# A change to a kernel

A Trainium2 kernel in raw Bass. Each change is traced through the code before it is run; then its result is given, and at the end why.

## The inputs

From the reference program:

~~~python
kernel_name = 'mk_gps_d2_gnn_r8_1a3e74'
~~~

The reference program's inputs, by name, type and shape:

~~~text
x: float32 [6250, 256]
src: int32 [200000]
dst: int32 [200000]
edge_weight: float32 [200000]
L0_gnn_Wq: float32 [256, 25]
L0_gnn_bq: float32 [25]
L0_gnn_Wk: float32 [256, 25]
L0_gnn_bk: float32 [25]
L0_mix_Wqkv: float32 [768, 256]
L0_mix_ln1_g: float32 [256]
L0_mix_ln1_b: float32 [256]
L0_mix_W1: float32 [256, 256]
L0_mix_b1: float32 [256]
L0_mix_W2: float32 [256, 256]
L0_mix_b2: float32 [256]
L0_mix_ln2_g: float32 [256]
L0_mix_ln2_b: float32 [256]
L0_ffn_attention_mask: float32 [8, 1, 1, 512]
L0_ffn_wr: float32 [256, 1]
L0_ffn_br: float32 [1]
L0_ffn_w1: float32 [256, 1024]
L0_ffn_b1: float32 [1024]
L0_ffn_w2: float32 [1024, 256]
L0_ffn_b2: float32 [256]
L1_gnn_W: float32 [256, 256]
L1_gnn_b: float32 [256]
L1_mix_Wq: float32 [256, 256]
L1_mix_Wk: float32 [256, 256]
L1_mix_Wv: float32 [256, 256]
L1_mix_Wm: float32 [256, 256]
L1_mix_W1: float32 [512, 512]
L1_mix_W2: float32 [512, 256]
L1_mix_g1: float32 [256]
L1_mix_b1: float32 [256]
L1_mix_g2: float32 [256]
L1_mix_b2: float32 [256]
L1_ffn_Wr: float32 [256, 8]
L1_ffn_br: float32 [8]
L1_ffn_W1: float32 [8, 256, 512]
L1_ffn_b1: float32 [8, 512]
L1_ffn_W2: float32 [8, 512, 256]
L1_ffn_b2: float32 [8, 256]
L1_ffn_gamma: float32 [256]
L1_ffn_beta: float32 [256]
~~~

## The kernel

This version passes the check below. Parts that the changes do not touch are left out, as marked.

~~~python
import concourse.bass as bass
from concourse import mybir
from contextlib import ExitStack
import numpy as np
F32 = mybir.dt.float32
I32 = mybir.dt.int32
BF16 = mybir.dt.bfloat16
U16 = mybir.dt.uint16
ALU = mybir.AluOpType
ACT = mybir.ActivationFunctionType
AX = mybir.AxisListType
P = 128
N, D, E = 6250, 256, 200000
KF = D // P
B = 125
NB = N // B
CH = 2
NC = NB // CH
TOK = CH * B
SUB = 4
G = P * SUB
NG = -(-E // G)
EP = NG * G
EC = EP // P
NS = NG + NB - 1
RING = 8
LAG = 4
AHEAD = 6
RW = 3
SMALL = 25
HEADS, HD = 8, 32
HH = P // HD
LN_EPS, ATT_EPS = 1e-5, 1e-6
TOPK = N // 2 - 1
SLOT = 17
# ... lines 36 to 42 stand in the diff
    def __init__(self, eng, sem):
        self.eng, self.sem, self.base, self.n = eng, sem, 0, 0
    def __call__(self, ins):
        ins.then_inc(self.sem, 1)
        self.n += 1
        self.eng.wait_ge(self.sem, self.base + self.n)
    def mark(self, ins):
        ins.then_inc(self.sem, 1)
        self.n += 1
    def all(self):
        self.eng.wait_ge(self.sem, self.base + self.n)
def settle(pool, cell, settled, before):
    pool.wait_ge(settled, before)
    pool.tensor_tensor(cell, cell, cell, ALU.add).then_inc(settled, 1)
class loop:
    def __init__(self, eng, times, steps=None, per=0):
        self.eng, self.times, self.steps, self.per = eng, times, steps, per
    def __enter__(self):
        self.f = self.eng.Fori(0, self.times)
        t = self.f.__enter__()
        if self.steps:
            s = self.steps
            self.before = s.base + s.n
            s.base, s.n = self.before + t * self.per, 0
        return t
    def __exit__(self, *a):
        if self.steps and a[0] is None:
            s = self.steps
            assert s.n == self.per, (s.n, self.per)
            s.base, s.n = self.before + self.times * self.per, 0
        return self.f.__exit__(*a)
def gps_kernel(nc, A, out):
    ctx = ExitStack()
    phase_sems = []
    def sem(name):
        held = nc.semaphore(name)
        phase_sems.append((held, held.__enter__()))
        return phase_sems[-1][1]
    def pool_dma_sem(name):
        return ctx.enter_context(nc.semaphore(name))
    def end_phase():
        with nc.Block() as block:
            @block.sync
            def _(sp):
                for _, s in phase_sems:
                    sp.sem_clear(s)
        while phase_sems:
            phase_sems.pop()[0].__exit__(None, None, None)
    def sb(c, name, shape, dt=F32):
        return c.enter_context(nc.sbuf_tensor(name, shape, dt))
    def pb(c, name, shape=(P, 512), dt=F32):
        return c.enter_context(nc.psum_tensor(name, list(shape), dt))
    def one(ap):
        return ap.rearrange("p a n -> p (a n)")
    def rows(dram):
        return dram.rearrange("(b p) d -> p b d", p=B)
    table0 = nc.dram_tensor("table0", [N, D + SMALL], F32).ap()
    table1 = nc.dram_tensor("table1", [N, D], F32).ap()
    spill_rec = [nc.dram_tensor(f"spill_rec{i}", [P, EC, RW], F32).ap() for i in range(2)]
    spill_pos = [nc.dram_tensor(f"spill_pos{i}", [P, EC], I32).ap() for i in range(2)]
    rec_d = [nc.dram_tensor(f"records{i}", [EP, RW], F32).ap() for i in range(2)]
    with ctx:
        ident = sb(ctx, "ident", [P, P])
        ones = sb(ctx, "ones", [P, P])
        lower = sb(ctx, "lower", [P, P])
        iota_n = sb(ctx, "iota_n", [P, B])
        iota_p = sb(ctx, "iota_p", [P, 1])
        eps = sb(ctx, "eps", [P, 1])
        ident16 = sb(ctx, "ident16", [P, P], BF16)
        cell = sb(ctx, "cell", [1, 1], I32)
        slot_pos = sb(ctx, "slot_pos", [P, 2, SLOT], I32)
        slot_rec = sb(ctx, "slot_rec", [P, 2, SLOT, RW])
        sent = [pool_dma_sem(f"sent{h}") for h in range(2)]
        sent_unsorted = [pool_dma_sem(f"sent_unsorted{h}") for h in range(2)]
        step_blk = [sb(ctx, f"step_blk{i}", [1, NS], I32) for i in range(2)]
        step_grp = [sb(ctx, f"step_grp{i}", [1, NS], I32) for i in range(2)]
        first_step = [sb(ctx, f"first_step{i}", [1, NG + 1], I32) for i in range(2)]
        step_node = [sb(ctx, f"step_node{i}", [P, NS]) for i in range(2)]
        X = sb(ctx, "X", [B, NB, D])
        room = sb(ctx, "room", [P, NB, D])
# ... lines 123 to 140 left out
        def own_room(p, n, after=False):
# ... lines 142 to 148 left out
        class Places:
            def __init__(self, dve, steps, blk, base, pos, posi, first, n, origin, scratch):
                self.dve, self.st, self.n = dve, steps, n
                self.cols, self.at = slice(first, first + n), slice(first - origin, first - origin + n)
# ... lines 153 to 192 left out
        def sort_edges():
            names = ("dst", "src")
            with ExitStack() as c:
# ... lines 196 to 202 left out
                mv_first = Turns("head", HEAD_TURNS)
# ... lines 204 to 232 left out
                with nc.Block() as block:
                    @block.sync
                    def _(sp):
# ... lines 236 to 248 left out
                        mv_first.sp(sp, 0, HEAD_TURNS)
# ... lines 250 to 281 left out
                    def _(dve):
# ... lines 283 to 359 left out
                        with dve.If(dve.value_load(fallen[0:1, 0:1], min_val=0, max_val=EP) > 0):
                            st(dve.memset(scan[:, :], 1.0))
                            for first in range(0, EC, WIDE):
                                every = Places(dve, st, blkd, base_d, scan, blki, first, min(WIDE, EC - first), 0, scratch)
# ... lines 364 to 380 left out
                turns = EC // (2 * SLOT)
# ... lines 382 to 395 left out
        class Mover:
# ... lines 397 to 402 left out
            def sp(self, sp):
                m = SLOT
# ... lines 405 to 411 left out
            def pool(self, pool):
                m = SLOT
# ... lines 414 to 426 left out
        class Turns:
            def __init__(self, name, turns):
# ... lines 429 to 431 left out
                moved[0] += 2 * SLOT * turns
            def sp(self, sp, first, n):
                def turn(i):
                    for h in range(2):
                        at = self.at + first * 2 * SLOT + h * SLOT
                        cols = bass.ds(i * (2 * SLOT) + at, SLOT)
                        if not (isinstance(i, int) and self.at + first == 0):
                            sp.wait_ge(sent[h], i * (16 * SLOT) + 8 * (self.at + first * 2 * SLOT))
                        sp.dma_start(slot_rec[:, h, :, :], spill_rec[1][:, cols, :]).then_inc(self.filled[h], 16)
                        sp.dma_start(slot_pos[:, h, :], spill_pos[1][:, cols]).then_inc(self.filled[h], 16)
                if self.at + first == 0:
                    turn(0)
                    first, n = 1, n - 1
# ... lines 445 to 447 left out
            def pool(self, pool):
                with loop(pool, self.turns) as i:
                    for h in range(2):
                        pool.wait_ge(self.filled[h], i * 32 + 32)
                        settle(pool, cell[0:1, 0:1], self.settled, i * 2 + h)
                        for j in range(SLOT):
# ... lines 454 to 456 left out
                for h in range(2):
                    pool.wait_ge(sent[h], 8 * (self.at + 2 * SLOT * self.turns))
        class Rsqrt:
# ... lines 460 to 466 left out
            def moments(self, dve, st, first, rows_of):
                for b in range(CH):
                    st.mark(dve.bn_stats(self.stats[:, first + b, :], rows_of[b]))
                st.all()
                for b in range(CH):
                    st.mark(dve.bn_aggr(self.mv[:, first + b, :], self.stats[:, first + b, :]))
# ... lines 473 to 534 left out
        def first_layer(edge, turns, batches):
            with ExitStack() as c:
# ... lines 537 to 567 left out
                with nc.Block() as block:
                    @block.sync
                    def _(sp):
                        done = 0
                        for i, (first, n, before) in enumerate(batches):
# ... lines 573 to 576 left out
                            sp.dma_start(spill_pos[1][:, first:first + n], posi[:, first:first + n]).then_inc(spilled, 16)
# ... lines 578 to 677 left out
                    def _(act):
# ... lines 679 to 700 left out
                        for k in range(NC):
# ... lines 702 to 716 left out
                            act.activation(edge["kT"][:, k * CH:(k + 1) * CH, :], psKT[0:SMALL, 0:TOK].rearrange("p (b n) -> p b n", b=CH),
# ... lines 718 to 750 left out
                    def _(dve):
# ... lines 752 to 776 left out
                        places = [Places(dve, steps, blkf, base, pos, posi, first, n, 0, scratch) for first, n, _ in batches]
# ... lines 778 to 794 left out
                        st.mark(dve.tensor_reduce(edge["m"][:, :], k_all[:, :, :], AX.X, ALU.add))
                        st.mark(dve.memset(edge["l"][:, :], 1.0))
# ... lines 797 to 843 left out
        def second_layer(edge_l, turns, batches):
            BITS = 16
            with ExitStack() as c:
# ... lines 847 to 932 left out
                with nc.Block() as block:
                    @block.sync
                    def _(sp):
                        done = 0
                        for i, (first, n, before) in enumerate(batches):
# ... lines 938 to 941 left out
                            sp.dma_start(spill_pos[1][:, first:first + n], posi[:, first - first_col:first - first_col + n]).then_inc(stored, 16)
# ... lines 943 to 1178 left out
                    def _(dve):
# ... lines 1180 to 1259 left out
                        for first, n, _ in batches:
                            p = Places(dve, steps, blkf, base, pos, posi, first, n, first_col, scratch)
# ... lines 1262 to 1405 left out
        def transposed(c, name, srcs):
# ... lines 1407 to 1423 left out
            def pe_chunks(pe, first, second):
                def chunk(k, end):
                    pe.wait_ge(xT_done, k * n_src + n_src)
                    first(k)
# ... lines 1428 to 1448 left out
        def mlp(name, srcs, experts, width, func, per, final, setup=None, extra=(), store=None):
            nk, nf = KF * len(srcs), width // P
            with ExitStack() as c:
# ... lines 1452 to 1466 left out
                with nc.Block() as block:
# ... lines 1468 to 1480 left out
                    def _(pe):
                        pe.wait_ge(loaded, n_loads)
                        def first(k):
# ... lines 1484 to 1501 left out
                        pe_chunks(pe, first, second)
# ... lines 1503 to 1593 left out
        def edge_softmax(edge):
            name, W = "gat", D + SMALL
            kT, m, l = edge["kT"], edge["m"], edge["l"]
# ... lines 1597 to 1851 left out
                lg, ex, rw, sc, top = (sb(c, f"{name}_{x}", [1, n_e]) for x in ("lg", "ex", "rw", "sc", "top"))
                mx, sm = sb(c, name + "_mx", [1, 1]), sb(c, name + "_sm", [1, 1])
                ps, ps2, ps3 = pb(c, name + "_ps"), pb(c, name + "_ps2"), pb(c, name + "_ps3")
                loaded, own, col_done, mean_mm, mT_done, lg_mm, to_exp, exp_done, w_done, w_mm = (
                    sem(f"{name}_{x}") for x in ("loaded", "own", "col", "mean_mm", "mT", "lg_mm", "to_exp", "exp", "w", "w_mm"))
                with nc.Block() as block:
                    @block.sync
                    def _(sp):
                        sp.dma_start(wr[:, :, :], A["L1_ffn_Wr"]).then_inc(loaded, 16)
                        sp.dma_start(br[:, :], A["L1_ffn_br"]).then_inc(loaded, 16)
                    @block.tensor
                    def _(pe):
                        pe.wait_ge(col_done, 1)
                        for f in range(KF):
                            last = pe.matmul(ps[:, f:f + 1], colsum[:, f * P:(f + 1) * P], ones[0:B, 0:1], start=True, stop=True)
                        last.then_inc(mean_mm, 1)
                        pe.wait_ge(mT_done, 1)
                        pe.wait_ge(loaded, 32)
                        for f in range(KF):
                            last = pe.matmul(ps2[0:1, 0:n_e], mT[:, f:f + 1], wr[:, f, :], start=(f == 0), stop=(f == KF - 1))
                        last.then_inc(lg_mm, 1)
                        pe.wait_ge(w_done, 1)
                        pe.matmul(ps3[0:B, 0:2], ones[0:1, 0:B], lg[:, 0:2], start=True, stop=True).then_inc(w_mm, 1)
                    @block.scalar
                    def _(act):
                        for i in range(3):
                            act.wait_ge(to_exp, i + 1)
                            k = n_e if i < 2 else 2
                            act.activation(ex[:, 0:k], lg[:, 0:k], ACT.Exp).then_inc(exp_done, 1)
                    @block.vector
                    def _(dve):
                        st = Steps(dve, own)
                        dve.tensor_reduce(colsum[:, :], XN[0:B, :, :].rearrange("p b d -> p d b"), AX.X, ALU.add).then_inc(col_done, 1)
                        dve.wait_ge(mean_mm, 1)
                        dve.tensor_scalar(mT[:, :], ps[:, 0:KF], 1.0 / N, None, ALU.mult).then_inc(mT_done, 1)
                        dve.wait_ge(lg_mm, 1)
                        dve.wait_ge(loaded, 32)
                        st(dve.tensor_tensor(lg[:, :], ps2[0:1, 0:n_e], br[:, :], ALU.add))
                        def softmax(i, k, dst):
                            st(dve.tensor_reduce(mx[:, :], lg[:, 0:k], AX.X, ALU.max))
                            dve.tensor_scalar(lg[:, 0:k], lg[:, 0:k], mx[:, 0:1], None, ALU.subtract).then_inc(to_exp, 1)
                            dve.wait_ge(exp_done, i + 1)
                            st(dve.tensor_reduce(sm[:, :], ex[:, 0:k], AX.X, ALU.add))
                            st(dve.reciprocal(sm[:, :], sm[:, :]))
                            st(dve.tensor_scalar(dst, ex[:, 0:k], sm[:, 0:1], None, ALU.mult))
                        softmax(0, n_e, rw[:, :])
                        st(dve.tensor_scalar(sc[:, :], rw[:, :], float(N), cap, ALU.mult, ALU.max))
                        st(dve.reciprocal(sc[:, :], sc[:, :]))
                        st(dve.tensor_scalar(sc[:, :], sc[:, :], cap, None, ALU.mult))
                        st(dve.tensor_tensor(lg[:, :], rw[:, :], sc[:, :], ALU.mult))
                        softmax(1, n_e, rw[:, :])
                        st(dve.max(top[:, :], rw[:, :]))
                        st(dve.max_index(topi[:, :], top[:, :], rw[:, :]))
                        st(dve.tensor_copy(lg[:, 0:2], top[:, 0:2]))
                        softmax(2, 2, rw[:, 0:2])
                        dve.tensor_copy(lg[:, 0:2], rw[:, 0:2]).then_inc(w_done, 1)
                        dve.wait_ge(w_mm, 1)
                        dve.tensor_copy(topw[:, :], ps3[0:B, 0:2])
        sort_edges()
        end_phase()
        XN = sb(ctx, "XN", [P, NB, D])
        def blk(k, b):
            return bass.ds(k * CH + b, 1)
        def scaled(dve, st, norm, dst, src_of, gain, offset, freed=None):
            for b in range(CH):
                last = dve.scalar_tensor_tensor(dst[:, b, :], src_of(b), norm.mean(b), gain[:, :], ALU.subtract, ALU.mult)
                if b < CH - 1 or freed is None:
                    st.mark(last)
            if freed is not None:
                last.then_inc(freed[0], 1)
                dve.wait_ge(freed[0], freed[1])
            st.all()
            for b in range(CH):
                st.mark(dve.scalar_tensor_tensor(dst[:, b, :], dst[:, b, :], norm.rstd(b), offset[:, :], ALU.mult, ALU.add))
            st.all()
        edge = {"m": sb(ctx, "edge_m", [B, NB]), "l": sb(ctx, "edge_l", [B, NB])}
        with ExitStack() as c0:
            edge["kT"] = sb(c0, "edge_kT", [SMALL, NB, B])
            first_layer(edge, FIRST_TURNS, [(HEAD_COLS, 408, HEAD_COLS // (2 * SLOT) - HEAD_TURNS), (HEAD_COLS + 408, 204, 16)])
            end_phase()
# ... lines 1932 to 1938 stand in the diff
        end_phase()
        layer_norm("ln_h", X, XN)
        end_phase()
        topi = sb(ctx, "topi", [1, 8], mybir.dt.uint32)
        topw = sb(ctx, "topw", [B, 2])
        route_experts(topi, topw)
        end_phase()
        bb = sb(ctx, "expert_bias", [B, D])
        held = {}
        def expert(name, shape):
            def load(sp, e):
                if e not in held:
                    held[e] = sp.value_load(topi[0:1, e:e + 1], min_val=0, max_val=7)
                return shape(A[name][bass.ds(held[e], 1)])
            return load
        def both_biases(dve, st, b2, held):
            st(dve.tensor_scalar(bb[:, :], b2[0][:, :], topw[:, 0:1], None, ALU.mult))
            st(dve.scalar_tensor_tensor(bb[:, :], b2[1][:, :], topw[:, 1:2], bb[:, :], ALU.mult, ALU.add))
        def mixed(dve, st, k, ys, b2, tmp, fin, norm, held):
            st(dve.scalar_tensor_tensor(tmp[:, :, :], ys[0], topw[:, 0:1], XN[0:B, bass.ds(k * CH, CH), :], ALU.mult, ALU.add))
            dve.scalar_tensor_tensor(tmp[:, :, :], ys[1], topw[:, 1:2], tmp[:, :, :], ALU.mult, ALU.add).then_inc(fin, 1)
            dve.wait_ge(fin, k + 1)
            st(dve.tensor_tensor(tmp[:, :, :], tmp[:, :, :], bb[:, :].unsqueeze(1).broadcast_to([B, CH, D]), ALU.add))
            norm.of(dve, st, lambda b: tmp[:, b, :])
            scaled(dve, st, norm, tmp, lambda b: tmp[:, b, :], held[0], held[1])
            x = X[:, bass.ds(k * CH, CH), :]
            return dve.tensor_tensor(x, x, tmp[:, :, :], ALU.add)
        s_out = pool_dma_sem("out_written")
        def written(sp, done):
            with loop(sp, NC) as k:
                sp.wait_ge(done, k + 1)
                sp.dma_start(rows(out)[:, bass.ds(k * CH, CH), :], X[:, bass.ds(k * CH, CH), :]).then_inc(s_out, 16)
            sp.wait_ge(s_out, 16 * NC)
        spec = (expert("L1_ffn_W1", lambda a: a.rearrange("e p k f -> (e p) k f")), expert("L1_ffn_b1", lambda a: a.rearrange("e p f -> (e p) f")),
                expert("L1_ffn_W2", lambda a: a.rearrange("e p f d -> (e p) f d")), expert("L1_ffn_b2", lambda a: a.rearrange("e d -> (e d)").partition_broadcast(B)))
        mlp("ffn1", [XN], [spec, spec], 2 * D, ACT.Gelu, RowNorm.PER + 2 + 2 * CH, mixed, setup=both_biases,
            extra=(A["L1_ffn_gamma"], A["L1_ffn_beta"]), store=written)
        end_phase()
def lay_out(inputs):
    a = {k: np.asarray(v) for k, v in inputs.items()}
    def halves(w):
        return np.ascontiguousarray(w.reshape(-1, P, w.shape[-1]).transpose(1, 0, 2))
    def edges(v, fill):
        out = np.full((P * EC,), fill, v.dtype)
        out[:E] = v
        return out.reshape(P, EC)
    o = {"x": a["x"], "src": None, "dst": None}
    pad_key = NB * B + B // 2
    o["src"], o["dst"] = edges(a["src"], pad_key), edges(a["dst"], pad_key)
    o["edge_weight"] = edges(a["edge_weight"], 0)
    wq, wk = a["L0_gnn_Wq"], a["L0_gnn_Wk"]
    o["L0_gnn_Wqk"] = halves(np.concatenate([wq, wk], 1))
    o["L0_gnn_bqk"] = np.concatenate([a["L0_gnn_bq"], a["L0_gnn_bk"]])[None]
    o["L0_gnn_bk"] = a["L0_gnn_bk"][:, None]
    w = a["L0_mix_Wqkv"].T
    o["L0_mix_Wq"], o["L0_mix_Wkv"] = halves(w[:, :D]), halves(w[:, D:])
    o["L0_mix_W1"], o["L0_mix_W2"] = halves(a["L0_mix_W1"].T), halves(a["L0_mix_W2"].T)
    o["L0_mix_b1"] = np.ascontiguousarray(a["L0_mix_b1"].reshape(-1, P).T)
    for n in ("L0_mix_b2", "L0_mix_ln1_g", "L0_mix_ln1_b", "L0_mix_ln2_g", "L0_mix_ln2_b", "L0_ffn_b2", "L0_ffn_br",
              "L1_gnn_b", "L1_mix_g1", "L1_mix_b1", "L1_mix_g2", "L1_mix_b2", "L1_ffn_gamma", "L1_ffn_beta", "L1_ffn_b2"):
        o[n] = a[n]
    for n in ("L0_mix_ln1_g", "L0_mix_ln1_b", "L1_mix_g1", "L1_mix_b1"):
        o[n + "T"] = np.ascontiguousarray(a[n].reshape(-1, P).T)
    o["L0_ffn_wr"] = a["L0_ffn_wr"].reshape(-1)
    o["L0_ffn_w1"], o["L0_ffn_w2"] = halves(a["L0_ffn_w1"]), halves(a["L0_ffn_w2"])
    o["L0_ffn_b1"] = np.ascontiguousarray(a["L0_ffn_b1"].reshape(-1, P).T)
    o["L1_gnn_W"] = halves(a["L1_gnn_W"])
    o["L1_mix_Wq"] = halves(a["L1_mix_Wq"])
    o["L1_mix_Wkv"] = halves(np.concatenate([a["L1_mix_Wk"], a["L1_mix_Wv"]], 1))
    for n in ("L1_mix_Wm", "L1_mix_W1", "L1_mix_W2", "L1_ffn_Wr"):
        o[n] = halves(a[n])
    o["L1_ffn_br"] = a["L1_ffn_br"][None]
    o["L1_ffn_W1"] = np.stack([halves(x) for x in a["L1_ffn_W1"]])
    o["L1_ffn_W2"] = np.stack([halves(x) for x in a["L1_ffn_W2"]])
    o["L1_ffn_b1"] = np.ascontiguousarray(a["L1_ffn_b1"].reshape(8, -1, P).transpose(0, 2, 1))
    return o
def kernel(**inputs):
    import concourse.bacc as bacc
    from concourse.bass_utils import run_bass_kernel_spmd
    arrays = lay_out(inputs)
# ... lines 2019 to 2024 left out
~~~

## The check

Each version is built for the chip and then run in the instruction-level simulator with its race detector on. The run must end, and the outputs must be finite and agree with the reference within bounds. A version can fail by a data race, a semaphore race, a deadlock, NaN or inf, wrong values, a read of memory that it has not written, or a refusal by the build. The simulator fills memory that was never written with NaN and refuses most reads of bytes that still belong to an earlier tile.

## Change 1, to the kernel above

~~~diff
--- before.py
+++ after.py
@@ -36,7 +36,7 @@
 BIG = 1e30
 HEAD_COLS = 170
 HEAD_TURNS = 1
-FIRST_TURNS = 12
+FIRST_TURNS = 16
 ACT_BLKS = 27
 R, R_DVE = 5, 3
 class Steps:
@@ -1932,7 +1932,7 @@
             edge_softmax(edge)
             end_phase()
         left = EC // (2 * SLOT) - HEAD_TURNS - FIRST_TURNS
-        second_layer(edge["l"], left, [(782, 238, 10), (1020, 544, 17)])
+        second_layer(edge["l"], left, [(first, n, first // (2 * SLOT) - HEAD_TURNS - FIRST_TURNS) for first, n in ((782, 238), (1020, 544))])
         end_phase()
         assert moved[0] == EC, moved
         edge_sums()
~~~

### Trace

1. Hunk 1 sets `FIRST_TURNS` from 12 to 16. It touches the `turns` argument of `first_layer`, the `Turns` column offsets over `spill_rec[1]`/`spill_pos[1]`, semaphores `sent[h]`, `filled`, `settled`, and `left`. Hunk 2 replaces the literal batches of `second_layer` by a comprehension: columns and widths stay, and the third field becomes `first // (2 * SLOT) - HEAD_TURNS - FIRST_TURNS`. No tile, bank or tag is added.

2. Constants. G = 128*4 = 512, NG = ceil(200000/512) = 391, EP = 200192, EC = 200192/128 = 1564. One turn covers 2*17 = 34 columns, so there are 46 turns exactly. `left` was 46-1-12 = 33 and becomes 46-1-16 = 29.

3. Does every column move once? `moved[0] += 2 * SLOT * turns` gives 34, then 34+544 = 578, then 578+986 = 1564. `assert moved[0] == EC, moved` holds.

4. Do the first-layer batches still fit? They are (170, 408, 170//34-1 = 4) and (578, 204, 16). The third field reads as the count of this phase's turns whose columns exist before that batch is stored. Turns 0..3 cover 34..169, placed by the sort phase. Turns 4..15 cover 170..577, which batch 0 writes. So 16 is the largest count that batch 0 alone supports, and the new constant lands exactly on it. Turn 15 starts at 34+15*34 = 544 and ends at 577; batch 1 starts at 578. No column of batch 1 is read in this phase.

5. Could the loop over batches mishandle the new total? Before, batch 1 had field 16 with only 12 turns, so the omitted lines 573 to 576 had to cap it. Now cap and field agree: 4 turns, then 12, and nothing remains afterwards, the same zero remainder as a capped 12. The wait that orders the store of batch 0 before turn 4 is in omitted lines; it already had to protect turns 4 to 11, and the added turns 12 to 15 read the same batch.

6. Values of `sent`. In the first layer `at` = 34. Turn 0 waits `8 * 34` = 272, which is the head's 17 DMAs of 16 per half. For a call with first = 4, i = 0 the wait is 8*(34+136) = 1360 = 5*272, the completion of five turns. The last, i = 11, waits 3264-272+1360 = 4352 = 16*272. Each slot half is therefore overwritten only after all scatters of the previous turn are complete, as the Trainium skill's DMA page requires: the full increment means all data landed. The Pool side closes with `pool.wait_ge(sent[h], 8 * (self.at + 2 * SLOT * self.turns))` = 8*578 = 4624 = 17*272, reachable.

7. `filled` and `settled`. Two loads of 16 per half per turn give 32; Pool waits `i * 32 + 32`, at most 512 for i = 15, and SP issues 16 turns. `settle` waits `i * 2 + h`, ending at 31, with one increment after each. Both counts match, and producers and consumers share the same `turns`.

8. Second layer offsets. `at` = 578. Fields become 782//34-17 = 23-17 = 6 and 1020//34-17 = 30-17 = 13; the old formula gives 10 and 17, equal to the old literals. First six turns: 578..781, exactly batch 1 of the first layer (578+204 = 782). Next seven: 782..1019, batch (782, 238). Last sixteen: 1020..1563, batch (1020, 544). Neither a turn reads ahead of its store nor is a store left unread.

9. Are columns 578..781 in DRAM by then? They were already read first by old second-layer turns 4 to 9, after the phase ended; old turns 0 to 3 read 442..577, which moved into the first layer. The reads that cross the phase boundary are now a subset of the earlier ones, so no new crossing dependence appears.

10. Start of the second layer: turn 0 waits 8*578 = 4624, the value Pool waited for in step 6. `sent` comes from `pool_dma_sem` and is not in `phase_sems`, so `end_phase` does not clear it. The last turn, i = 28 in absolute terms, waits 4624+28*272 = 12240 = 45*272; the end is 12512 = 46*272.

11. Could SP hang by doing twelve turns before storing batch 1? Those turns need only Pool and columns of batch 0, both independent of batch 1's store by the printed lines. Other SP work in the first layer is omitted and cannot be judged.

12. Ranking: no fault found. The riskiest access is first-layer turn 15 reading up to column 577; the batch tuple `(HEAD_COLS + 408, 204, 16)` closes it, as 16 turns fit before batch 1. A pass is forecast.

Verdict before the run: it passes the check (chance of passing: 90 in 100).

### Result

The version passed the check. It also gave the right result on a Trainium2 chip.

## Why change 1 passed

A near version read memory that it had not written, or went out of bounds:

~~~text
RuntimeError: Attempt to read data for DRAM tensor spill_pos1 accessed memory that's uninitialized
~~~

From that version to this one:

~~~diff
--- before.py
+++ after.py
@@ -1933,5 +1933,5 @@
             end_phase()
         left = EC // (2 * SLOT) - HEAD_TURNS - FIRST_TURNS
-        second_layer(edge["l"], left, [(782, 238, 10), (1020, 544, 17)])
+        second_layer(edge["l"], left, [(first, n, first // (2 * SLOT) - HEAD_TURNS - FIRST_TURNS) for first, n in ((782, 238), (1020, 544))])
         end_phase()
         assert moved[0] == EC, moved
~~~

The place most easily broken is the third field of each second-layer batch, which by its arithmetic is the number of turns SP may run before that batch is stored. Turns are counted from where the earlier phases stopped, so the field depends on `FIRST_TURNS`. With 16, the second layer starts at column 34 + 544 = 578, and columns up to 781 are already in DRAM from the first layer's batches (170, 408) and (578, 204). That is 204 / 34 = 6 turns.

The expression `first // (2 * SLOT) - HEAD_TURNS - FIRST_TURNS` gives 6 and 13, so the seventh turn, which starts at 782, comes after the batch (782, 238), and the turn at 1020 after the batch (1020, 544).

The near version kept the literals 10 and 17. Ten turns from 578 reach column 917, so the turns from 782 on load `spill_pos[1]` columns that SP had not yet stored. The message names exactly that tensor, `spill_pos1`, as uninitialized; it names no column, so the seventh turn as the first offender is likely. With `FIRST_TURNS` at 12 the same literals were right, because the second layer began at 442 and ten turns ended at 781. The deciding rule comes from the code: a turn's columns must be stored before SP loads them. The new version also gave the right result on the chip.

The trace in hindsight. The forecast was right. Step 8 decided it: it recomputed the fields as 6 and 13 and matched them to columns 578..781, 782..1019 and 1020..1563. Step 4 did the same for the first layer, where turn 15 ends at 577. 

Step 5 rested on left-out lines: the cap for a field of 16 with 12 turns, and the wait that orders a store before its turns. Step 11 left other SP work open. The run settles both doubts for this version. Step 12 named turn 15 of the first layer as the riskiest access; the near version's failure shows that the second-layer fields were at least as exposed.

To carry over. When a constant moves loop turns from one phase to another, recompute every hard-coded turn count in the later phase, and check that the last column loaded before each store lies below that store's first column.
